# Moving the per-quad max transpose two score tiles later, with new ring positions and `max_done` counts on the sync, tensor and vector engines

A Trainium2 kernel in raw Bass, reviewed for correctness before it was run.

## The reference

~~~python
import numpy as np
import jax
import jax.numpy as jnp
def _softmax(x, axis=-1):
    return jax.nn.softmax(x, axis=axis)
def _gelu(x):
    return jax.nn.gelu(x, approximate=True)
def _silu(x):
    return jax.nn.silu(x)
def _sigmoid(x):
    return jax.nn.sigmoid(x)
def _layernorm(x, axis=-1, eps=1e-05):
    m = jnp.mean(x, axis=axis, keepdims=True)
    v = jnp.var(x, axis=axis, keepdims=True)
    return (x - m) / jnp.sqrt(v + eps)
def _scatter_add(tgt, idx, src, axis=0):
    return tgt.at[idx].add(src)
def _segment_sum(src, seg, n):
    return jax.ops.segment_sum(src, seg, n)
kernel_name = 'mk_xattn_ffn_d1_seqx_r4_b64dce'
def setup_inputs(seed: int=0):
    np.random.seed(seed)
    _w = jnp.asarray
    def _rec_inputs():
        import jax
        import jax.numpy as jnp
        _rk = jax.random.key(seed)
        x = -0.0002928 + 1 * jax.random.normal(jax.random.fold_in(_rk, 1), (8, 512, 256), jnp.float32)
        _lenS = 512 - jax.random.randint(jax.random.fold_in(_rk, 7), (8,), 0, max(1, 512 // 4) + 1, jnp.int32)
        _lenS2 = 512 - jax.random.randint(jax.random.fold_in(_rk, 8), (8,), 0, max(1, 512 // 4) + 1, jnp.int32)
        _ctx_1024P = jax.random.normal(jax.random.fold_in(_rk, 11), (8, 16, 256), jnp.float32)
        _ctx_1024c = jax.random.dirichlet(jax.random.fold_in(_rk, 511), 0.3 * jnp.ones((16,), jnp.float32), (8, 512))
        _ctx_1024t = jnp.einsum('bsk,bkd->bsd', _ctx_1024c, _ctx_1024P)
        _ctx_1024t = _ctx_1024t * jax.lax.rsqrt(jnp.mean(jnp.square(_ctx_1024t)) + 1e-12) * 0.953939
        ctx_1024 = -1.39393e-06 + 0.999914 * (_ctx_1024t + 0.3 * jax.random.normal(jax.random.fold_in(_rk, 611), (8, 512, 256), jnp.float32))
        return (x, ctx_1024)
    x, ctx_1024 = _rec_inputs()
    def _L0_xattn_setup():
        import jax, jax.numpy as jnp
        import numpy as np
        import math
        NUM_HEADS = 16
        SIZE = 256
        HEAD_SIZE = SIZE // NUM_HEADS
        B, S = (2, 512)
        def _split_heads(x):
            b, s, _ = x.shape
            return x.reshape(b, s, NUM_HEADS, HEAD_SIZE).transpose(0, 2, 1, 3)
        key = jax.random.key(seed)
        ks = jax.random.split(key, 11)
        sc = 1.0 / math.sqrt(SIZE)
        inp = {'q': jax.random.normal(ks[0], (B, S, SIZE), dtype=jnp.float32), 'k': jax.random.normal(ks[1], (B, S, SIZE), dtype=jnp.float32), 'v': jax.random.normal(ks[2], (B, S, SIZE), dtype=jnp.float32), 'Wq': jax.random.normal(ks[3], (SIZE, SIZE), dtype=jnp.float32) * sc, 'bq': jax.random.normal(ks[4], (SIZE,), dtype=jnp.float32) * sc, 'Wk': jax.random.normal(ks[5], (SIZE, SIZE), dtype=jnp.float32) * sc, 'bk': jax.random.normal(ks[6], (SIZE,), dtype=jnp.float32) * sc, 'Wv': jax.random.normal(ks[7], (SIZE, SIZE), dtype=jnp.float32) * sc, 'bv': jax.random.normal(ks[8], (SIZE,), dtype=jnp.float32) * sc, 'Wo': jax.random.normal(ks[9], (SIZE, SIZE), dtype=jnp.float32) * sc, 'bo': jax.random.normal(ks[10], (SIZE,), dtype=jnp.float32) * sc}
        return inp
    _L0_xattn_all = _L0_xattn_setup()
    _L0_xattn_in = {k: v for k, v in _L0_xattn_all.items() if k in ('Wq', 'bq', 'Wk', 'bk', 'Wv', 'bv', 'Wo', 'bo')}
    del _L0_xattn_all
    def _L0_ffn_setup():
        import jax, jax.numpy as jnp
        import numpy as np
        NUM_GEMMS = 8
        HIDDEN = 256
        INTER = 1024
        key = jax.random.key(seed)
        k_x, k_w1, k_b1, k_w2, k_b2 = jax.random.split(key, 5)
        x = jax.random.normal(k_x, (8, 512, HIDDEN), dtype=jnp.float32)
        s1 = 1.0 / np.sqrt(HIDDEN)
        s2 = 1.0 / np.sqrt(INTER)
        W1 = jax.random.uniform(k_w1, (NUM_GEMMS, INTER, HIDDEN), jnp.float32, -s1, s1)
        b1 = jax.random.uniform(k_b1, (NUM_GEMMS, INTER), jnp.float32, -s1, s1)
        W2 = jax.random.uniform(k_w2, (NUM_GEMMS, HIDDEN, INTER), jnp.float32, -s2, s2)
        b2 = jax.random.uniform(k_b2, (NUM_GEMMS, HIDDEN), jnp.float32, -s2, s2)
        return {'x': x, 'W1': W1, 'b1': b1, 'W2': W2, 'b2': b2}
    _L0_ffn_all = _L0_ffn_setup()
    _L0_ffn_in = {k: v for k, v in _L0_ffn_all.items() if k in ('W1', 'b1', 'W2', 'b2')}
    del _L0_ffn_all
    return {'x': x, 'ctx_1024': ctx_1024, 'L0_xattn_Wq': _L0_xattn_in['Wq'], 'L0_xattn_bq': _L0_xattn_in['bq'], 'L0_xattn_Wk': _L0_xattn_in['Wk'], 'L0_xattn_bk': _L0_xattn_in['bk'], 'L0_xattn_Wv': _L0_xattn_in['Wv'], 'L0_xattn_bv': _L0_xattn_in['bv'], 'L0_xattn_Wo': _L0_xattn_in['Wo'], 'L0_xattn_bo': _L0_xattn_in['bo'], 'L0_ffn_W1': _L0_ffn_in['W1'], 'L0_ffn_b1': _L0_ffn_in['b1'], 'L0_ffn_W2': _L0_ffn_in['W2'], 'L0_ffn_b2': _L0_ffn_in['b2']}
def reference(x, ctx_1024, L0_xattn_Wq, L0_xattn_bq, L0_xattn_Wk, L0_xattn_bk, L0_xattn_Wv, L0_xattn_bv, L0_xattn_Wo, L0_xattn_bo, L0_ffn_W1, L0_ffn_b1, L0_ffn_W2, L0_ffn_b2):
    import jax
    import jax.numpy as jnp
    def _L0_xattn_ref(q, k, v, Wq, bq, Wk, bk, Wv, bv, Wo, bo):
        import jax, jax.numpy as jnp
        import numpy as np
        import math
        NUM_HEADS = 16
        SIZE = 256
        HEAD_SIZE = SIZE // NUM_HEADS
        B, S = (2, 512)
        def _split_heads(x):
            b, s, _ = x.shape
            return x.reshape(b, s, NUM_HEADS, HEAD_SIZE).transpose(0, 2, 1, 3)
        qh = _split_heads(q @ Wq.T + bq) / math.sqrt(HEAD_SIZE)
        kh = _split_heads(k @ Wk.T + bk)
        vh = _split_heads(v @ Wv.T + bv)
        scores = jnp.einsum('bhqd,bhkd->bhqk', qh, kh)
        attn = jax.nn.softmax(scores, axis=-1)
        ctx = jnp.einsum('bhqk,bhkd->bhqd', attn, vh)
        ctx = ctx.transpose(0, 2, 1, 3).reshape(q.shape[0], -1, SIZE)
        return ctx @ Wo.T + bo
    def _L0_ffn_ref(x, W1, b1, W2, b2):
        import jax, jax.numpy as jnp
        import numpy as np
        NUM_GEMMS = 8
        HIDDEN = 256
        INTER = 1024
        orig_shape = x.shape
        token_num = int(np.prod(orig_shape[:-1]))
        m = token_num // NUM_GEMMS
        xg = x.reshape(NUM_GEMMS, m, HIDDEN)
        h1 = jnp.einsum('gmh,goh->gmo', xg, W1) + b1[:, None, :]
        h2 = jnp.einsum('gmo,gho->gmh', h1, W2) + b2[:, None, :]
        return h2.reshape(orig_shape)
    x = x + _L0_xattn_ref(_layernorm(x, axis=-1), ctx_1024, ctx_1024, L0_xattn_Wq, L0_xattn_bq, L0_xattn_Wk, L0_xattn_bk, L0_xattn_Wv, L0_xattn_bv, L0_xattn_Wo, L0_xattn_bo)
    x = x + _L0_ffn_ref(_layernorm(x, axis=-1), L0_ffn_W1, L0_ffn_b1, L0_ffn_W2, L0_ffn_b2)
    return x
_drawn_inputs = setup_inputs
def setup_inputs(seed=0):
    import zlib
    import numpy as np
    out = dict(_drawn_inputs(seed))
    spreads = {}
    factors = {'L0_xattn_bq': 4.595, 'L0_xattn_bk': 8.0, 'L0_ffn_b1': 3.302, 'L0_ffn_b2': 3.791}
    for name, (base, spread) in spreads.items():
        noise = np.random.default_rng([zlib.crc32(name.encode()), seed]).standard_normal(out[name].shape)
        drawn = base * np.exp(spread * noise) if base else spread * noise
        out[name] = jnp.asarray(drawn.astype(out[name].dtype))
    for name, factor in factors.items():
        out[name] = (out[name] * factor).astype(out[name].dtype)
    return out
~~~

## The kernel before

This version passed the check below.

Parts that the change does not touch are left out, as marked.

~~~python
from contextlib import ExitStack
import concourse.bass as bass
from concourse import mybir
F32 = mybir.dt.float32
F32R = mybir.dt.float32r
ALU = mybir.AluOpType
ACT = mybir.ActivationFunctionType
AX = mybir.AxisListType
P = 128
B = 8
S = 512
D = 256
H = 16
HD = D // H
INTER = 1024
C = S // P
F = D // P
OC = INTER // P
QUADS = H // 4
UNITS = QUADS * 16
LEAD = 28
FIRST_LEAD = 26
EPS = 1e-5
SCALE = float(HD) ** -0.5
SLOTS = ((0, 0), (1, 0), (0, 1))
HALF = 64
KN, KS = HALF - 1, HALF
PAIRS = H // 2
NATS = 3
LAST = B - 1
B2_STEPS = 11
WQ, WK, WV, WO = range(4)
ST_HEADS = ((0, 0), (0, 1), (1, 0), (1, 1))
NAT_HEADS = ((0, 1), (0, 0), (1, 1), (1, 0))
STACKS = 2 * len(SLOTS) * 16
QK_ORDER = ((1, 0), (1, 1), (0, 0), (0, 1))
QK_BANKS = (0, 1, 0, 1)
FIRST_BANKS = (0, 1, 4, 5)
RING = UNITS + QUADS
STEPS = ((0, 0), (0, 1), (1, 0), (1, 1))
XT_UNITS = (1, 2)
K_UNITS = (5, 6, 8, 9)
Q_UNITS = (12, 13, 15, 16)
WO_UNITS = (20, 21, 23, 24)
V_UNITS = (28, 29, 31, 32)
YT_UNITS = (36, 37)
Z_UNITS = (40, 41, 43, 44)
B2_UNIT = 50
W21_UNITS = ({50: (0,), 51: (1,), 52: (2,), 53: (3, 4), 54: (5,), 55: (6,), 56: (7,)},
             {57: (0, 1), 58: (2,), 59: (3,), 60: (4,), 61: (5, 6), 62: (7,)})
LAST_ST = 42
LAST_WO_BANKS = (4, 5, 6, 1)
LAST_SUMS_BANK, LAST_INV_BANK = 2, 3
LAST_YT_BANKS = (4, 5)
LAST_Z_BANKS = (0, 3, 7, 2)
def xattn_ffn(nc, x, ctxT, wqT, bq, wkT, bk, wvT, bv, woT, bo, w1, b1, w2T, b2, out):
    with ExitStack() as stack:
        def sb(name, shape, dt=F32):
            return stack.enter_context(nc.sbuf_tensor(name, shape, dt))
        def pb(name):
            return stack.enter_context(nc.psum_tensor(name, [P, S], F32))
        def sem(name):
            return stack.enter_context(nc.semaphore(name))
# ... lines 64 to 94 left out
        vs = sb("vs", [P, C, H, 32])
        neg_max = sb("neg_max", [P, 2, P])
        max_hi = sb("max_hi", [16, P], F32R)
        probs = [sb(f"probs{i}", [P, 4, S]) for i in range(2)]
        even_ctx = sb("even_ctx", [P, S])
# ... lines 100 to 116 left out
        inv_dram = nc.dram_tensor("inv_dram", (4, 2, S), F32, kind="Internal").ap()
# ... lines 118 to 141 left out
        pv_done = sem("pv_done")
        maxT_done = sem("maxT_done")
        maxT_half = sem("maxT_half")
        xT_done = sem("xT_done")
        qk_done = sem("qk_done")
# ... lines 147 to 167 left out
        w21_ready = sem("w21_ready")
        max_done = sem("max_done")
        lo_ready = sem("lo_ready")
        v_ready = sem("v_ready")
# ... lines 172 to 181 left out
        attn_ready = sem("attn_ready")
        ctx_ready = sem("ctx_ready")
        y_loaded = sem("y_loaded")
        xbo_ready = sem("xbo_ready")
        yb_ready = sem("yb_ready")
        b2_step = sem("b2_step")
        b2_part_ready = sem("b2_part_ready")
        last_even = sem("last_even")
        last_comb = sem("last_comb")
        last_sums = sem("last_sums")
        last_recip = sem("last_recip")
        last_inv = sem("last_inv")
        last_attn = sem("last_attn")
        last_wo = sem("last_wo")
        last_y = sem("last_y")
        last_norm = sem("last_norm")
        last_z = sem("last_z")
        passed = {e.engine: sem(f"passed_{n}") for e, n in
                  ((nc.sync, "sp"), (nc.vector, "dve"), (nc.gpsimd, "pool"), (nc.tensor, "pe"))}
        def at_nat(n):
            return n + n // 16
        def at_maxT(g):
            return 17 * g + 16
        def ring(at):
            return nat_bank[at % NATS]
        def st_of(u, prep):
            return (st_bank + nat_bank)[u % 3] if not prep and u >= LAST_ST else st_bank[u % 2]
        def nats_of(b, u, post, prep):
            if not post and FIRST_LEAD + 2 * u < u + LEAD:
                return [(b, FIRST_LEAD + 2 * u + i) for i in range(2)]
            n = u + LEAD
            if n < UNITS:
                return [(b, n)]
            return [(b + 1, n - UNITS)] if prep else []
        def maxT_of(b, u, prep):
            n = u + LEAD
            if n % 16 or (n > UNITS and not prep):
                return None
            return (b, n // 16 - 1) if n <= UNITS else (b + 1, (n - UNITS) // 16 - 1)
        CONSTS_QK = 4 * 16
        CONSTS = 4 * 16
        def wait(eng, s, value):
            if not (isinstance(value, int) and value <= 0):
                eng.wait_ge(s, value)
        def wait_apart(eng, s, value):
            wait(eng, s, value)
            if not isinstance(value, int):
                eng.sem_inc(passed[eng.engine], 1)
        def turns(eng, turn):
            turn(0, False, True, True)
            turn(1, True, True, True)
            with eng.Fori(2, B - 2) as b:
                turn(b, True, True, True)
            turn(B - 2, True, True, False)
            turn(B - 1, True, False, False)
        block = stack.enter_context(nc.Block())
        @block.sync
        def _(sp):
            def load_x(b):
                sp.dma_start(x_in[:, :, :], x[b].rearrange("(p c) d -> p c d", c=C)).then_inc(x_loaded, 16)
            def load_ctx(b):
                sp.dma_start(ctx_in[:, :, :], ctxT[b].rearrange("f p s -> p f s")).then_inc(ctx_loaded, 16)
            def load_y(b):
                wait_apart(sp, stored, 32 * b)
                sp.dma_start(y[:, :, :], x[b].rearrange("(p c) d -> p c d", c=C)).then_inc(y_loaded, 16)
            def load_ffn(b):
                sp.dma_start(w1_in[:, :, :], w1[b].rearrange("(p o) d -> p o d", o=OC)).then_inc(ffn_loaded, 16)
                sp.dma_start(w2_in[:, :, :], w2T[b].rearrange("(p o) d -> p o d", o=OC)).then_inc(ffn_loaded, 16)
                sp.dma_start(b1_in[:, :], b1[b].rearrange("(p o) -> p o", o=OC)).then_inc(ffn_loaded, 16)
                sp.dma_start(b2_in[:, :], b2[b].rearrange("(a d) -> a d", a=1)).then_inc(ffn_loaded, 16)
            def stack_quad(b, g):
                wait_apart(sp, st_done, UNITS * (b - 1) + 16 * g + 16)
                rows = slice(64 * (g % 2), 64 * (g % 2) + 64)
                for which, dst in ((1, ks), (0, qs)):
                    wait_apart(sp, lo_ready, 4 * b + QK_ORDER.index((which, g // 2)) + 1)
                    for s, halves in enumerate(SLOTS):
                        src = (hi, lo)[halves[which]]
                        sp.dma_start(dst[s:P:4, 2 * g:2 * g + 2, :].bitcast(F32),
                                     src[rows, which, g // 2, :].bitcast(F32)).then_inc(stacked[g], 16)
            def store_max(b, g):
                wait_apart(sp, max_done, RING * b + at_maxT(g) + 1)
                wait_apart(sp, st_done, UNITS * (b - 1) + 16 * g + 16)
                dst = qs[KN:P:HALF, 2 * g:2 * g + 2, :].bitcast(F32)
                sp.dma_start(dst.rearrange("a h (c t) -> a (h c) t", c=C),
                             max_hi[:, :].bitcast(F32)).then_inc(max_rows, 16)
            def store_out(b, half):
                wait_apart(sp, out_ready, 2 * b + half + 1)
                sp.dma_start(out[b].rearrange("(p c) d -> p c d", c=C)[:, 2 * half:2 * half + 2, :],
                             y[:, 2 * half:2 * half + 2, :]).then_inc(stored, 16)
            def gather_sums(b, pair):
                n = 2 * b + pair
                wait_apart(sp, even_out, n + 1)
                wait_apart(sp, odd_copied, n + 1)
                wait_apart(sp, recip_ready, n)
                sp.dma_start(sums[0:64, :], even_sum[16:P:32, :]).then_inc(sums_in, 16)
                sp.dma_start(sums[64:P, :], odd_sum[0:P:32, :]).then_inc(sums_in, 16)
            def save_inverse(b, pair):
                n = 2 * b + pair
                wait_apart(sp, recip_ready, n + 1)
                wait_apart(sp, inv_ready, 16 * n)
                for t in range(2):
# ... lines 283 to 291 left out
            def turn(b, post, prep, load):
                if post:
                    gather_sums(b - 1, 1)
                store_max(b, 1)
                if post:
                    stack_quad(b, 3)
                if load:
                    wait_apart(sp, norm_ready[0], 4 * (b + 2))
                    load_x(b + 2)
                if post:
                    save_inverse(b - 1, 1)
                    spread_inverse(b - 1, 1)
                    wait_apart(sp, w21_done, 2 * b)
                    wait_apart(sp, b2_part_ready, b)
                    load_ffn(b)
                store_max(b, 2)
                if prep:
                    stack_quad(b + 1, 0)
                if load:
                    wait_apart(sp, ctx_ready, b + 2)
                    load_ctx(b + 2)
                if prep:
                    stack_quad(b + 1, 1)
                gather_sums(b, 0)
                store_max(b, 3)
                save_inverse(b, 0)
                spread_inverse(b, 0)
                if post:
                    store_out(b - 1, 0)
                    store_out(b - 1, 1)
                if prep:
                    stack_quad(b + 1, 2)
                load_y(b)
                if prep:
                    store_max(b + 1, 0)
            def load_w(which, src, done):
                sp.dma_start(w_in[:, which], src.rearrange("(f p) d -> p f d", p=P)).then_inc(done, 16)
            load_x(0)
            load_ctx(0)
            load_w(WK, wkT, const_qk)
            sp.dma_start(bqk[:, 1, :], bk).then_inc(const_qk, 16)
            load_w(WQ, wqT, const_qk)
            sp.dma_start(bq_in[:, :], bq).then_inc(const_qk, 16)
            load_w(WV, wvT, const_in)
            sp.dma_start(bv_all[:, 0, :], bv.partition_broadcast(P)).then_inc(const_in, 16)
# ... lines 337 to 342 left out
            for g in range(QUADS):
# ... lines 344 to 348 left out
                if g == 3:
                    store_max(0, 0)
                stack_quad(0, g)
            turns(sp, turn)
            store_out(LAST, 0)
            store_out(LAST, 1)
            sp.wait_ge(stored, 32 * B)
        @block.tensor
        def _(pe):
            mm = nc.tensor.matmul
            def stay_warm(n, bank):
                for _ in range(n):
                    mm(misc[bank][:, 0:P], ones[:, :], ident[:, :], start=True, stop=True)
            def nat(b, n):
                g, c, (jj, jp) = n // 16, n % 16 // 4, NAT_HEADS[n % 4]
                rows = slice(HALF * jp, HALF * jp + KN)
                if n % 16 == 0:
                    wait(pe, stacked[g], STACKS * (b + 1))
                at = at_nat(n)
                wait(pe, max_done, RING * b + {0: -1, 1: 0, 2: -2}.get(at, at - 2))
                mm(ring(at)[:, :], qs[rows, 2 * g + jj, c * P:(c + 1) * P], ks[rows, 2 * g + jj, :],
                   start=True, stop=True).then_inc(nat_done, 1)
            def maxT(b, g, rows):
                at = at_maxT(g)
                wait_apart(pe, max_done, RING * b + at)
                cols = slice(rows.start, rows.stop)
                return nc.tensor.transpose(ring(at)[:, cols],
                                           neg_max[rows, g % 2, :], ident[rows, cols])
            def st(b, u, prep):
                g, kc, (jj, jp) = u // 16, u % 16 // 4, ST_HEADS[u % 4]
                rows = slice(HALF * jp, HALF * jp + KS)
                if u % 16 == 0:
                    wait(pe, max_rows, 16 * (4 * b + g + 1))
                wait(pe, exp_done, UNITS * b + u - (2 if not prep and u >= LAST_ST + 2 else 1))
                mm(st_of(u, prep)[:, :], ks[rows, 2 * g + jj, kc * P:(kc + 1) * P], qs[rows, 2 * g + jj, :],
                   start=True, stop=True).then_inc(st_done, 1)
            def pv(b, n):
                g, kc = n // 4, n % 4
                if kc == 0:
                    wait(pe, v_stacked, 4 * b + g + 1)
                    pair = 2 * b + g // 2
                    if g % 2:
                        wait(pe, even_out, pair + 1)
                    else:
                        wait(pe, odd_out, pair)
                wait(pe, exp_done, UNITS * b + 4 * n + 4)
                for j in range(4):
                    last = mm(pv_bank[32 * j:32 * j + 32, :], vs[:, kc, 4 * g + j, :],
                              probs[n % 2][:, j, :], start=(kc == 0), stop=(kc == 3),
                              tile_position=(0, 32 * j), skip_group_check=True)
                last.then_inc(pv_done, 1)
            def product(dst, left, right, start=True, stop=True):
                for n, (i, j) in enumerate(((0, 0), (1, 0), (0, 1))):
                    last = mm(dst, left[i], right[j], start=start and n == 0, stop=stop and n == 2)
                return last
            def halves(pair, *index):
                return [t[index] for t in pair]
            ALL = slice(None)
            TILES = (slice(0, HALF), slice(HALF, P))
            TERMS = ((0, 0), (1, 0), (0, 1))
            def order(phase):
                return (0, 1) if phase == 0 else (1, 0)
            def crossed(job, count, phase):
                if phase == 1:
# ... lines 413 to 418 left out
            def transposed(phase, job, done):
                for c in range(C):
                    for t in order(phase):
                        f, rows = t ^ phase, TILES[t]
                        last = nc.tensor.transpose(misc[f][:, c * P + HALF * t:c * P + HALF * t + HALF],
                                                   normed[rows, c, f * P:(f + 1) * P], ident[rows, rows])
                        if c == C - 1:
                            last.then_inc(done if phase else half_done[job], 1)
            def xT(b, f, bank):
                wait(pe, norm_ready[0], 4 * b + 4)
                transposeT(bank, f, xT_done)
            def qk(b, i, bank, f):
                which, m = QK_ORDER[i]
                src, w = ((normedT_hi, normedT_lo), WQ) if which == 0 else ((ctx_hi, ctx_lo), WK)
                last = product(misc[bank][:, :], halves((w_hi, w_lo), ALL, w, f, slice(m * P, (m + 1) * P)),
                               halves(src, ALL, f, ALL), start=(f == 0), stop=(f == F - 1))
                if f == F - 1:
                    last.then_inc(qk_done, 1)
            def qk_step(which, phase, f):
                src, w = ((normedT_hi, normedT_lo), WQ) if which == 0 else ((ctx_hi, ctx_lo), WK)
                for n, (i, j) in enumerate(TERMS):
                    for t in order(phase):
                        m, rows = t ^ phase, TILES[t]
                        last = mm(misc[m][:, :], (w_hi, w_lo)[i][rows, w, f, m * P:(m + 1) * P], src[j][rows, f, :],
                                  start=(phase == 0 and f == 0 and n == 0), stop=(phase == 1 and f == F - 1 and n == 2))
                        if f == F - 1 and n == 2:
                            last.then_inc(qk_done if phase else half_done["qk"[which]], 1)
            def rows_step(job, lefts, rights, phase, s, done):
                top = 2 * len(lefts) - 2
                for f in range(F):
                    for n, (i, j) in enumerate(TERMS[:top + 1]):
                        for t in order(phase):
                            half, rows = t ^ phase, TILES[t]
                            c = 2 * half + s
                            last = mm(misc[half][:, s * D:(s + 1) * D], lefts[i][rows, f, c * P:(c + 1) * P],
                                      rights[j](rows, f), start=(phase == 0 and s == 0 and f == 0 and n == 0),
                                      stop=(phase == 1 and s == 1 and f == F - 1 and n == top), skip_group_check=True)
                            if s == 1 and f == F - 1 and n == top:
                                last.then_inc(done if phase else half_done[job], 1)
            def weight(w):
                return [lambda rows, f, part=part: part[rows, w, f, :] for part in (w_hi, w_lo)]
            def merged():
                return [lambda rows, f: w21[rows, f, :]]
            def v(b, c, bank):
                for f in range(F):
# ... lines 464 to 468 left out
            def wo_part(dst, c, f):
                return mm(dst, attnT[:, f, c * P:(c + 1) * P], wo_in[:, f, :], start=(f == 0), stop=(f == F - 1))
            def b2sum(b):
                wait(pe, b2_part_ready, b + 1)
                mm(misc[0][:, D:2 * D], ones[:, :], b2_part[:, 0, :], start=True, stop=False,
                   skip_group_check=True).then_inc(b2_done, 1)
            def z_part(dst, c, f, start):
                return mm(dst, yT_in[:, f, c * P:(c + 1) * P], w21[:, f, :], start=start, stop=(f == F - 1))
            def w21_part(n, bank):
                f, o = n // OC, n % OC
# ... lines 479 to 482 left out
            def w21_step(phase, o, b2):
                for t in order(phase):
                    f, rows = t ^ phase, TILES[t]
                    last = mm(misc[f][:, 0:D], w1_in[rows, o, f * P:(f + 1) * P], w2_in[rows, o, :],
                              start=(phase == 0 and o == 0 and not (b2 and f == 0)),
                              stop=(phase == 1 and o == OC - 1), skip_group_check=True)
                    if o == OC - 1:
                        last.then_inc(w21_done if phase else half_done["w21"], 1)
            def jobs(b, u, post, prep):
                if prep and u in XT_UNITS:
                    phase = XT_UNITS.index(u)
                    if phase == 0:
                        wait(pe, w21_ready, b if post else 1)
                        wait(pe, b2_ready, b if post else 0)
                        wait_apart(pe, norm_ready[0], 4 * b + 8)
                    crossed("xT", 2 * b + 2, phase)
# ... lines 499 to 515 left out
                if post and u in WO_UNITS:
                    phase, half = STEPS[WO_UNITS.index(u)]
                    if u == WO_UNITS[0]:
                        wait(pe, w21_ready, b)
                        wait(pe, b2_ready, b)
                        wait(pe, raw_ready[0], 2 * b + 2 if prep else 0)
                        wait(pe, attn_ready, 2 * b)
                    if half == 0:
                        crossed("wo", 2 * b, phase)
                    rows_step("wo", (attnT,), [lambda rows, f: wo_in[rows, f, :]], phase, half, wo_done)
                if prep and u in V_UNITS:
                    phase, half = STEPS[V_UNITS.index(u)]
                    if u == V_UNITS[0]:
                        wait(pe, y_ready, 2 * b if post else 0)
                        wait(pe, raw_ready[0], 2 * b + 2)
                    if half == 0:
                        crossed("v", 2 * b + 2, phase)
                    rows_step("v", (ctx_hi, ctx_lo), weight(WV), phase, half, v_done)
                if post and u in YT_UNITS:
                    phase = YT_UNITS.index(u)
                    if phase == 0:
                        wait(pe, v_ready, 2 * b + 4 if prep else 0)
                        wait(pe, y_ready, 2 * b)
                        wait_apart(pe, norm_ready[1], 4 * b)
                    crossed("yT", 2 * b, phase)
                    transposed(phase, "yT", yT_done)
                if post and u in Z_UNITS:
                    phase, half = STEPS[Z_UNITS.index(u)]
                    if u == Z_UNITS[0]:
                        wait(pe, yT_ready, 2 * b)
                        wait(pe, w21_ready, b)
                    if half == 0:
                        crossed("z", 2 * b, phase)
                    rows_step("z", (yT_in,), merged(), phase, half, z_done)
                for phase in range(2):
                    for o in W21_UNITS[phase].get(u, ()) if post else ():
                        if phase == 0 and o == 0:
                            wait(pe, out_ready, 2 * b)
                            wait(pe, ffn_loaded, 64 * (b + 1))
                        if o == 0:
                            crossed("w21", 2 * b, phase)
                        w21_step(phase, o, prep)
            def turn(b, post, prep, load):
                for u in range(UNITS):
                    turned = maxT_of(b, u, prep)
                    if turned:
                        maxT(*turned, TILES[1]).then_inc(maxT_half, 1)
                    st(b, u, prep)
                    for row, n in nats_of(b, u, post, prep):
                        nat(row, n)
                    if turned:
                        wait_apart(pe, maxT_half, 4 * turned[0] + turned[1])
                        maxT(*turned, TILES[0]).then_inc(maxT_done, 1)
                    if u % 4 == 2:
                        if prep and u == B2_UNIT:
                            wait(pe, out_ready, 2 * b if post else 0)
                            wait(pe, v_ready, 2 * b + 4)
                            b2sum(b)
                        if u > 4:
                            pv(b, u // 4 - 1)
                        elif post:
                            pv(b - 1, 15)
                    jobs(b, u, post, prep)
            pe.wait_ge(pool_set, 3)
            pe.wait_ge(dve_set, 1)
            stay_warm(24, 7)
            pe.wait_ge(ctx_ready, 1)
            pe.wait_ge(w_ready, 1)
            for f in range(F):
                qk(0, 0, FIRST_BANKS[0], f)
            xT(0, 0, 2)
            xT(0, 1, 3)
            for f in range(F):
                qk(0, 1, FIRST_BANKS[1], f)
            pe.wait_ge(xT_ready, 2)
            pe.wait_ge(w_ready, 2)
            for i in (2, 3):
                for f in range(F):
                    qk(0, i, FIRST_BANKS[i], f)
            pe.wait_ge(w_ready, 3)
            for c in range(C):
                v(0, c, 6 + c // 2)
            pe.wait_ge(lo_ready, 4)
            pe.wait_ge(dve_set, 5)
            pe.wait_ge(v_ready, 2)
            for n in range(FIRST_LEAD):
                if n == 16:
                    maxT(0, 0, slice(0, P)).then_inc(maxT_done, 1)
                nat(0, n)
                if n == 0:
                    pe.wait_ge(ffn_loaded, 64)
                if n < F * OC:
                    w21_part(n, n // OC)
            pe.wait_ge(rows_set, 2)
            pe.wait_ge(ones_in, 16)
            turns(pe, turn)
            pv(LAST, 15)
            pe.wait_ge(last_comb, 1)
            pe.wait_ge(exp_done, UNITS * B)
            for c in range(C):
                last = mm(misc[LAST_SUMS_BANK][:, 8 * c:8 * c + 8], odd_sum[:, c * P:(c + 1) * P],
                          pick[:, :, :].rearrange("p j t -> p (j t)"), start=True, stop=True)
            last.then_inc(last_sums, 1)
            pe.wait_ge(attn_ready, 2 * LAST + 1)
            pe.wait_ge(max_done, RING * B)
            pe.wait_ge(out_ready, 2 * LAST)
            pe.wait_ge(w21_ready, B)
            for c in range(C):
                wo_part(misc[LAST_WO_BANKS[c]][:, 0:D], c, 0)
            pe.wait_ge(last_recip, 1)
            for c in range(C):
                last = mm(misc[LAST_INV_BANK][:, c * P:(c + 1) * P],
                          even_sum[:, c * P:(c + 1) * P], ident[:, :], start=True, stop=True)
            last.then_inc(last_inv, 1)
            pe.wait_ge(odd_out, 2 * B)
            stay_warm(10, 7)
            pe.wait_ge(last_attn, 1)
            for c in range(C):
                wo_part(misc[LAST_WO_BANKS[c]][:, 0:D], c, 1).then_inc(last_wo, 1)
            pe.wait_ge(b2_part_ready, B)
            for c in range(C):
                mm(misc[LAST_Z_BANKS[c]][:, 0:D], ones[:, :], b2_part[:, 0, :], start=True, stop=False)
            pe.wait_ge(last_y, C)
            stay_warm(15, LAST_YT_BANKS[0])
            pe.wait_ge(norm_ready[1], 4 * LAST + 1)
# ... lines 641 to 651 left out
        def _(act):
# ... lines 653 to 718 left out
            def turn(b, post, prep, load):
                for u in range(UNITS):
# ... lines 721 to 733 left out
                    if post:
                        if u == 31:
                            wait(act, xT_done, 2 * (b + 2) if prep else 0)
                            wait(act, yT_done, 2 * (b - 1))
                        if u in (31, 32):
# ... lines 739 to 745 left out
                    if load:
                        if u == 56:
                            wait(act, yT_done, 2 * b if post else 0)
                            wait(act, xT_done, 2 * (b + 2))
                        if u in (56, 57):
# ... lines 751 to 777 left out
            act.wait_ge(w_ready, 3)
            act.wait_ge(ctx_loaded, 32)
            ctx_split(1)
            act.wait_ge(xT_done, 2)
            normalise(0, 1, x_in, 0, C)
            turns(act, turn)
            act.wait_ge(yT_done, 2 * LAST)
            normalise(1, LAST, y, 3, C)
            yT_copy(LAST, 0, LAST_YT_BANKS[0])
        @block.vector
        def _(dve):
            def row_max(b, n):
                g = n // 16
                wait(dve, nat_done, UNITS * b + n + 1)
                if n % 16 == 0:
                    wait(dve, maxT_done, 4 * b + g - 1)
                jj, jp = NAT_HEADS[n % 4]
                col = 8 * jp + 4 * jj + n % 16 // 4
                dve.tensor_reduce(neg_max[:, g % 2, col:col + 1], ring(at_nat(n))[:, :], AX.X, ALU.max,
                                  negate=True).then_inc(max_done, 1)
            def max_row(b, g):
                wait(dve, maxT_done, 4 * b + g + 1)
                wait(dve, max_rows, 16 * (4 * b + g))
                dve.tensor_copy(max_hi[:, :], ring(at_maxT(g))[0:16, 0:P]).then_inc(max_done, 1)
            def statistics(which, b, src, c0, c1):
                wait(dve, aggr_done[which], 4 * b)
                for c in range(c0, c1):
                    dve.bn_stats(stats[which][:, c, :], src[:, c, :]).then_inc(stat_done[which], 1)
            def aggregate(which, b):
                wait(dve, stat_done[which], 4 * b + 4)
                wait_apart(dve, norm_ready[which], 4 * b)
                for c in range(C):
                    dve.bn_aggr(mean_var[which][:, c, :], stats[which][:, c, :]).then_inc(aggr_done[which], 1)
            def lo_half(b, i, bank):
                which, m = QK_ORDER[i]
                wait(dve, hi_ready, 4 * b + i + 1)
                dve.scalar_tensor_tensor(lo[:, which, m, :], misc[bank][:, :], bqk[:, which, m:m + 1],
                                         hi[:, which, m, :].bitcast(F32), ALU.add,
                                         ALU.subtract).then_inc(lo_ready, 1)
            def rest(dst, src, hi_part, done):
                dve.tensor_tensor(dst, src, hi_part.bitcast(F32), ALU.subtract).then_inc(done, 1)
            def xT_rest(b, f, bank):
                wait(dve, xT_hi, 2 * b + f + 1)
                wait(dve, qk_done, 4 * b)
# ... lines 822 to 835 left out
            def w_rest(w):
                wait(dve, w_hi_ready, (WK, WQ, WV).index(w) + 1)
                dve.scalar_tensor_tensor(w_lo[:, w], w_in[:, w], SCALE if w == WQ else 1.0,
                                         w_hi[:, w].bitcast(F32), ALU.mult, ALU.subtract).then_inc(w_ready, 1)
            def v_copy(b, half, bank):
# ... lines 841 to 855 left out
                wait_apart(dve, inv_saved, 32 * n)
                dve.reciprocal(inv_small[:, :], sums[:, :]).then_inc(recip_ready, 1)
            def y_half(b, half, bank):
                wait(dve, wo_done, 2 * b + 2)
                wait(dve, xbo_ready, b + 1)
                dve.tensor_tensor(y[:, 2 * half:2 * half + 2, :],
                                  misc[bank][:, :].rearrange("p (c d) -> p c d", c=2),
                                  y[:, 2 * half:2 * half + 2, :], ALU.add).then_inc(y_ready, 1)
                wait(dve, y_ready, 2 * b + half + 1)
                statistics(1, b, y, 2 * half, 2 * half + 2)
            def out_half(b, half, bank):
                wait(dve, z_done, 2 * b + 2)
                wait(dve, yb_ready, b + 1)
                dve.tensor_tensor(y[:, 2 * half:2 * half + 2, :],
                                  misc[bank][:, :].rearrange("p (c d) -> p c d", c=2),
                                  y[:, 2 * half:2 * half + 2, :], ALU.add).then_inc(out_ready, 1)
            def turn(b, post, prep, load):
                for u in range(UNITS):
                    turned = maxT_of(b, u, prep)
                    if turned:
                        max_row(*turned)
                    for row, n in nats_of(b, u, post, prep):
                        row_max(row, n)
                    if prep and u == XT_UNITS[-1]:
                        xT_move(b + 1, 1)
                    if post and u == 3:
                        odd_quad(b - 1, 1)
                    if prep and u == K_UNITS[-1]:
                        qk_move(b + 1, 1, 0)
                    if post and u == 10:
                        invert(b - 1, 1)
                    if prep and u == Q_UNITS[-1]:
                        qk_move(b + 1, 0, 0)
                    if post:
                        if u in (24, 25):
                            y_half(b - 1, u - 24, u - 24)
                        if u == 26:
                            aggregate(1, b - 1)
                    if prep and u in (32, 33):
                        v_copy(b + 1, u - 32, u - 32)
                    if u == 35:
# ... lines 897 to 910 left out
            dve.memset(ones[:, :], 1.0).then_inc(dve_set, 1)
            dve.memset(neg_max[:, :, :], 0.0)
            dve.memset(ks[:, :, :].bitcast(F32), 0.0).then_inc(dve_set, 1)
            dve.wait_ge(pool_set, 3)
# ... lines 915 to 920 left out
            dve.tensor_copy(pick[:, :, 0], halves[:, 1, :, 0])
            dve.tensor_copy(pick[:, :, 1], halves[:, 0, :, 0]).then_inc(dve_set, 1)
            w_rest(WK)
            dve.wait_ge(ctx_hi_ready, 1)
            rest(ctx_lo[:, :, :], ctx_in[:, :, :], ctx_hi[:, :, :], ctx_ready)
            w_rest(WQ)
            dve.wait_ge(act_set, 1)
            lo_half(0, 0, FIRST_BANKS[0])
            for f in range(F):
                xT_rest(0, f, 2 + f)
            lo_half(0, 1, FIRST_BANKS[1])
            w_rest(WV)
            lo_half(0, 2, FIRST_BANKS[2])
            lo_half(0, 3, FIRST_BANKS[3])
            v_copy(0, 0, 6)
            v_copy(0, 1, 7)
            dve.wait_ge(x_loaded, 32)
            statistics(0, 1, x_in, 0, 4)
            aggregate(0, 1)
            for n in range(FIRST_LEAD):
                if n == 16:
                    max_row(0, 0)
                row_max(0, n)
            turns(dve, turn)
            dve.wait_ge(pv_done, 16 * B)
            dve.wait_ge(last_even, 1)
            dve.scalar_tensor_tensor(odd_sum[:, :], pv_bank[:, :], half_lo[:, 0:1], odd_sum[:, :],
                                     ALU.mult, ALU.add).then_inc(last_comb, 1)
            dve.wait_ge(even_masked, 2 * B)
            dve.wait_ge(attn_ready, 2 * LAST + 1)
            dve.scalar_tensor_tensor(pair_ctx[:, :], pv_bank[:, :], half_hi[:, 0:1], even_ctx[:, :],
                                     ALU.mult, ALU.add).then_inc(odd_out, 1)
            dve.wait_ge(last_sums, 1)
            dve.wait_ge(inv_saved, 32 * (2 * LAST + 1))
            dve.reciprocal(inv_small[:, :], misc[LAST_SUMS_BANK][:, 0:32]).then_inc(recip_ready, 1)
            dve.wait_ge(recip_ready, 2 * B)
            dve.tensor_copy(even_sum[:, :].rearrange("p (k i) -> p k i", i=HD),
                            inv_small[:, :].unsqueeze(2).to_broadcast([P, 32, HD])).then_inc(last_recip, 1)
            dve.wait_ge(last_inv, 1)
            dve.wait_ge(odd_out, 2 * B)
            dve.wait_ge(wo_done, 2 * LAST)
            dve.tensor_tensor(attnT[:, 1, :], pair_ctx[:, :], misc[LAST_INV_BANK][:, :],
                              ALU.mult).then_inc(last_attn, 1)
# ... lines 964 to 985 left out
        def _(pool):
# ... lines 987 to 1017 left out
            def v_stack(b, g):
                wait(pool, v_ready, 2 * b + 2)
                wait_apart(pool, pv_done, 16 * (b - 1) + 4 * g + 4)
                at = 16 * (g % 2)
                pool.tensor_copy(vs[:, :, 4 * g:4 * g + 4, at:at + 16],
                                 v_nat[:, :, 64 * g:64 * g + 64].rearrange("p c (h d) -> p c h d", h=4))\
                    .then_inc(v_stacked, 1)
# ... lines 1025 to 1108 left out
def kernel(**inputs):
# ... lines 1110 to 1113 left out
    def by_quad(w):
        heads = w.reshape((2, 2, 2, 2, HD) + w.shape[1:])
        return np.moveaxis(heads, 2, 4).reshape(w.shape)
    wo_rows = a["L0_xattn_Wo"].T.reshape(2, 2, 4, HD, D).transpose(0, 2, 1, 3, 4).reshape(D, D)
    arrays = {
# ... lines 1119 to 1135 left out
    args = [nc.dram_tensor(k, v.shape, mybir.dt.from_np(v.dtype), kind="ExternalInput").ap()
            for k, v in arrays.items()]
    args.append(nc.dram_tensor("out", (B, S, D), F32, kind="ExternalOutput").ap())
    xattn_ffn(nc, *args)
    r = run_bass_kernel_spmd(nc, [arrays], core_ids=[0])
    return r.results[0]["out"]
~~~

## The change

Each quad's running maxima are transposed on the tensor engine, copied out by the vector engine and stored as an extra row of `qs`. The change issues that transpose two `nat` products after the quad ends (`TURN_AFTER = 2`), so the tensor engine has other work while the last `row_max` reductions finish. Ring positions are renumbered: quad 3's transpose takes position 2 of the next row's ring. A small `memset` fills that position for row 0, and the last row, which has no following row, uses position 0.

~~~diff
--- before.py
+++ after.py
@@ -36,8 +36,9 @@
 QK_ORDER = ((1, 0), (1, 1), (0, 0), (0, 1))
 QK_BANKS = (0, 1, 0, 1)
 FIRST_BANKS = (0, 1, 4, 5)
 RING = UNITS + QUADS
+TURN_AFTER = 2
 STEPS = ((0, 0), (0, 1), (1, 0), (1, 1))
 XT_UNITS = (1, 2)
 K_UNITS = (5, 6, 8, 9)
 Q_UNITS = (12, 13, 15, 16)
@@ -198,11 +199,11 @@
         last_z = sem("last_z")
         passed = {e.engine: sem(f"passed_{n}") for e, n in
                   ((nc.sync, "sp"), (nc.vector, "dve"), (nc.gpsimd, "pool"), (nc.tensor, "pe"))}
         def at_nat(n):
-            return n + n // 16
-        def at_maxT(g):
-            return 17 * g + 16
+            return n + (n + 16 - TURN_AFTER) // 16
+        def at_maxT(g, prep):
+            return 17 * ((g + 1) % 4) + (TURN_AFTER if prep or g < 3 else 0)
         def ring(at):
             return nat_bank[at % NATS]
         def st_of(u, prep):
             return (st_bank + nat_bank)[u % 3] if not prep and u >= LAST_ST else st_bank[u % 2]
@@ -213,9 +214,9 @@
             if n < UNITS:
                 return [(b, n)]
             return [(b + 1, n - UNITS)] if prep else []
         def maxT_of(b, u, prep):
-            n = u + LEAD
+            n = u + LEAD - TURN_AFTER
             if n % 16 or (n > UNITS and not prep):
                 return None
             return (b, n // 16 - 1) if n <= UNITS else (b + 1, (n - UNITS) // 16 - 1)
         CONSTS_QK = 4 * 16
@@ -257,10 +258,10 @@
                     for s, halves in enumerate(SLOTS):
                         src = (hi, lo)[halves[which]]
                         sp.dma_start(dst[s:P:4, 2 * g:2 * g + 2, :].bitcast(F32),
                                      src[rows, which, g // 2, :].bitcast(F32)).then_inc(stacked[g], 16)
-            def store_max(b, g):
-                wait_apart(sp, max_done, RING * b + at_maxT(g) + 1)
+            def store_max(b, g, prep=True):
+                wait_apart(sp, max_done, RING * (b + g // 3) + at_maxT(g, prep) + 1)
                 wait_apart(sp, st_done, UNITS * (b - 1) + 16 * g + 16)
                 dst = qs[KN:P:HALF, 2 * g:2 * g + 2, :].bitcast(F32)
                 sp.dma_start(dst.rearrange("a h (c t) -> a (h c) t", c=C),
                              max_hi[:, :].bitcast(F32)).then_inc(max_rows, 16)
@@ -312,9 +313,9 @@
                     load_ctx(b + 2)
                 if prep:
                     stack_quad(b + 1, 1)
                 gather_sums(b, 0)
-                store_max(b, 3)
+                store_max(b, 3, prep)
                 save_inverse(b, 0)
                 spread_inverse(b, 0)
                 if post:
                     store_out(b - 1, 0)
@@ -367,11 +368,11 @@
                 at = at_nat(n)
                 wait(pe, max_done, RING * b + {0: -1, 1: 0, 2: -2}.get(at, at - 2))
                 mm(ring(at)[:, :], qs[rows, 2 * g + jj, c * P:(c + 1) * P], ks[rows, 2 * g + jj, :],
                    start=True, stop=True).then_inc(nat_done, 1)
-            def maxT(b, g, rows):
-                at = at_maxT(g)
-                wait_apart(pe, max_done, RING * b + at)
+            def maxT(b, g, rows, prep=True):
+                at = at_maxT(g, prep)
+                wait_apart(pe, max_done, RING * (b + g // 3) + (at - TURN_AFTER if prep or g < 3 else 0))
                 cols = slice(rows.start, rows.stop)
                 return nc.tensor.transpose(ring(at)[:, cols],
                                            neg_max[rows, g % 2, :], ident[rows, cols])
             def st(b, u, prep):
@@ -558,15 +559,15 @@
             def turn(b, post, prep, load):
                 for u in range(UNITS):
                     turned = maxT_of(b, u, prep)
                     if turned:
-                        maxT(*turned, TILES[1]).then_inc(maxT_half, 1)
+                        maxT(*turned, TILES[1], prep).then_inc(maxT_half, 1)
                     st(b, u, prep)
                     for row, n in nats_of(b, u, post, prep):
                         nat(row, n)
                     if turned:
                         wait_apart(pe, maxT_half, 4 * turned[0] + turned[1])
-                        maxT(*turned, TILES[0]).then_inc(maxT_done, 1)
+                        maxT(*turned, TILES[0], prep).then_inc(maxT_done, 1)
                     if u % 4 == 2:
                         if prep and u == B2_UNIT:
                             wait(pe, out_ready, 2 * b if post else 0)
                             wait(pe, v_ready, 2 * b + 4)
@@ -598,9 +599,9 @@
             pe.wait_ge(lo_ready, 4)
             pe.wait_ge(dve_set, 5)
             pe.wait_ge(v_ready, 2)
             for n in range(FIRST_LEAD):
-                if n == 16:
+                if n == 16 + TURN_AFTER:
                     maxT(0, 0, slice(0, P)).then_inc(maxT_done, 1)
                 nat(0, n)
                 if n == 0:
                     pe.wait_ge(ffn_loaded, 64)
@@ -616,9 +617,9 @@
                 last = mm(misc[LAST_SUMS_BANK][:, 8 * c:8 * c + 8], odd_sum[:, c * P:(c + 1) * P],
                           pick[:, :, :].rearrange("p j t -> p (j t)"), start=True, stop=True)
             last.then_inc(last_sums, 1)
             pe.wait_ge(attn_ready, 2 * LAST + 1)
-            pe.wait_ge(max_done, RING * B)
+            pe.wait_ge(max_done, RING * B + 1)
             pe.wait_ge(out_ready, 2 * LAST)
             pe.wait_ge(w21_ready, B)
             for c in range(C):
                 wo_part(misc[LAST_WO_BANKS[c]][:, 0:D], c, 0)
@@ -794,12 +795,12 @@
                 jj, jp = NAT_HEADS[n % 4]
                 col = 8 * jp + 4 * jj + n % 16 // 4
                 dve.tensor_reduce(neg_max[:, g % 2, col:col + 1], ring(at_nat(n))[:, :], AX.X, ALU.max,
                                   negate=True).then_inc(max_done, 1)
-            def max_row(b, g):
+            def max_row(b, g, prep=True):
                 wait(dve, maxT_done, 4 * b + g + 1)
                 wait(dve, max_rows, 16 * (4 * b + g))
-                dve.tensor_copy(max_hi[:, :], ring(at_maxT(g))[0:16, 0:P]).then_inc(max_done, 1)
+                dve.tensor_copy(max_hi[:, :], ring(at_maxT(g, prep))[0:16, 0:P]).then_inc(max_done, 1)
             def statistics(which, b, src, c0, c1):
                 wait(dve, aggr_done[which], 4 * b)
                 for c in range(c0, c1):
                     dve.bn_stats(stats[which][:, c, :], src[:, c, :]).then_inc(stat_done[which], 1)
@@ -872,9 +873,9 @@
             def turn(b, post, prep, load):
                 for u in range(UNITS):
                     turned = maxT_of(b, u, prep)
                     if turned:
-                        max_row(*turned)
+                        max_row(*turned, prep)
                     for row, n in nats_of(b, u, post, prep):
                         row_max(row, n)
                     if prep and u == XT_UNITS[-1]:
                         xT_move(b + 1, 1)
@@ -937,10 +938,12 @@
             dve.wait_ge(x_loaded, 32)
             statistics(0, 1, x_in, 0, 4)
             aggregate(0, 1)
             for n in range(FIRST_LEAD):
-                if n == 16:
+                if n == 16 + TURN_AFTER:
                     max_row(0, 0)
+                if n == TURN_AFTER:
+                    dve.memset(neg_max[:, 1, P - 1:P], 0.0).then_inc(max_done, 1)
                 row_max(0, n)
             turns(dve, turn)
             dve.wait_ge(pv_done, 16 * B)
             dve.wait_ge(last_even, 1)
~~~

## The check

The check is the build for the chip, then a run in the instruction-level simulator with its race detector on. The run must end, and the outputs must be finite and agree with the reference within bounds. The ways it can end:

A. it passes
B. a data race: two accesses to the same memory (SBUF, PSUM or DRAM) that nothing orders, a PSUM bank conflict among them
C. a semaphore race: a wait that different increments can meet, or an increment or clear that is not ordered with a wait and can change what the wait sees
D. deadlock or hang: instructions wait on each other for ever, whether the build finds the cycle, the simulator stops, or the run times out
E. NaN or inf turns up in an output or on the way
F. wrong values: finite, but they differ from the reference by more than the check allows
G. a read of memory that was never written or still holds another tile's data, or an access out of bounds
H. the build refuses the kernel: no space, an operand or instruction that the hardware rules do not allow, or a check of the builder such as low-precision accumulation
I. the chip stops the program with an error

## The review, before the run

**Ring positions.** `at_nat` now gives 0, 1, 3..18, 20..35, 37..52 and 54..67. `at_maxT` gives 19, 36 and 53, plus 2 of the next row for quad 3. These tile 0..67 exactly.

**Increments of `max_done`.** In row 0, `row_max` adds 64, the new memset adds one as position 2, and quads 0 to 2 add three, giving 68. Each later row gets position 2 from the previous row's quad 3. The last `max_row` makes the total 545, which matches `pe.wait_ge(max_done, RING * B + 1)` and `store_max(b, 3, prep)`.

**Program order.** `maxT_of` fires at u = 6, 22, 38 and 54, just before nats 34, 50, (b+1, 2) and (b+1, 18). DVE order therefore matches the positions. The prologue also agrees: memset before n = 2, `max_row(0, 0)` before n = 18.

**Data for the transpose.** Position 19 waits for 17, so positions 0..16 are done, and nat 15 sits at 16. Positions 36 and 53 wait for 34 and 51, covering nats 31 and 47. Quad 3 waits for `RING * (b + 1)`, which covers nat 63 at 67. Safe.

**Bank reuse in the steady state.**
- Positions 19, 36 and 53 reuse the banks of 16, 33 and 50, all covered.
- Position 2 reuses the bank of 65, covered.
- Nat position 5 waits for count 3, so the copy at position 2 is finished.
- Positions 0 and 1 follow 66 and 67 with waits -1 and 0. Safe.

**`neg_max` and `max_hi`.** The next quad's two early reductions use the other index of `neg_max`. The `maxT_done` wait at `n % 16 == 0` still covers the quad two back. `max_hi` is guarded by `max_rows`. The memset touches spare column 127 before `maxT(0, 1)` can read it.

**Deadlock.** In a turn, `nat` at position 37 waits only for 35, so it does not need the transpose whose second half follows it. The stores move two units later but still precede `st` at u = 16, 32, 48 and the next 0. No cycle found.

**Last row, quad 3: least trusted.** With `prep` false, `at_maxT(3, False)` is 0, so the transpose at u = 38 lands in `nat_bank[0]`. Before the change it was position 67, hence `nat_bank[1]`.

From `LAST_ST = 42`, `st_of` returns `(st_bank + nat_bank)[u % 3]`. With two score banks, u = 44 (44 % 3 = 2) selects `nat_bank[0]`. The old version was safe: PE had waited at u = 36 for position 66, and the transpose used another bank.

Now DVE's `tensor_copy(max_hi, ring(0)[0:16, 0:P])` reads `nat_bank[0]`, and PE overwrites it at `st(LAST, 44)`. The PE waits between u = 38 and u = 44 include these:
- `exp_done` up to 64·7 + 42, from ACT, which the visible code does not tie to this copy.
- `maxT_half`, PE's own.
- For `pv(8)`: `v_stacked`, and `odd_out` ≥ 15, which by the unit pattern comes from DVE at u = 35.
- For z: `w21_ready` and `yT_ready`. The DVE share of the latter, by the pattern of the other moves, belongs to u = 37, ahead of `max_row` at u = 38.

None proves that the copy has run. The first wait that does is `max_rows` at u = 48, through `store_max(LAST, 3)`. The tail wait for 545 is later still.

In simulated time the copy probably wins by several units, so values would be right, but nothing orders the two accesses. The Trainium skill's "PSUM — Partial Sum Buffer" page says engines must be kept apart by bank and quadrant. A hidden ACT or DVE line could supply an edge; none is visible.

**Shapes, dtypes and numerics.** Unchanged.

Chances: A 0.20, B 0.70, C 0.03, D 0.03, E 0.005, F 0.02, G 0.005, H 0.005, I 0.005.

Forecast: B.

## The result

The version failed with a data race.

~~~text
PsumBankConflict: PSUM bank conflict (core 0): PE WRITE(nat0) and the earlier DVE READ(nat0) both use PSUM bank 2, partitions 0-31, and nothing orders them: the earlier instruction is DVE instruction #781 and engine PE is only synchronized with DVE instructions through #780. Two engines may not access one 2048-byte PSUM bank within the same 32-partition quadrant at the same time, reads included and whether or not their bytes overlap (here partitions 0-15 on DVE and 0-127 on PE): the bank is one single-ported RAM per partition and the hardware does not arbitrate. On trn2 the NEFF runs to completion and NRT reports TRAINIUM_NC_ERROR_TYPE_PSUM_COLLISION (NRT_EXEC_COMPLETED_WITH_ERR, code 1004), a colliding read can return corrupted data and a colliding Activation or DVE write is mostly dropped; measured for every pairing of a PE write, an Activation read or write and a DVE read or write in one block, clean across quadrants and across banks. Order the two with a semaphore wait, or put them on different banks. (neuron-cc's scheduler fences such pairs, in a pass concourse does not run; Tile serializes the accesses to each PSUM bank.)
Prior Instruction I-6367 : DVE TensorCopy wait:S[max_rows]>=496 out=[dt.float32r@max_hi_set:[[128, 16], [1, 128]]] in=[dt.float32@nat0_set:[[512, 16], [1, 128]]]  update:S[max_done]++1
Current Instruction I-3712 :  PE Matmult wait:S[exp_done]>=490 out=[dt.float32@nat0_set:[[512, 128], [1, 512]]] in=[dt.float32r@qs_set+2048:[[4096, 64], [1, 512]], dt.float32r@ks_set+2432:[[4096, 64], [1, 128]]] start_tensor_calc=True stop_tensor_calc=True tile_size=(64, 128) tile_position=(0, 0)  update:S[st_done]++1
Prior Instruction Traceback:
  File 
~~~

## The repair

A later version passed the same check. Against the failing version:

~~~diff
--- before.py
+++ after.py
@@ -197,18 +197,20 @@
         last_y = sem("last_y")
         last_norm = sem("last_norm")
         last_z = sem("last_z")
         passed = {e.engine: sem(f"passed_{n}") for e, n in
                   ((nc.sync, "sp"), (nc.vector, "dve"), (nc.gpsimd, "pool"), (nc.tensor, "pe"))}
         def at_nat(n):
             return n + (n + 16 - TURN_AFTER) // 16
         def at_maxT(g, prep):
             return 17 * ((g + 1) % 4) + (TURN_AFTER if prep or g < 3 else 0)
+        def bank_of_maxT(g, prep):
+            return nat_bank[at_maxT(g, prep) % NATS if prep or g < 3 else 1]
         def ring(at):
             return nat_bank[at % NATS]
         def st_of(u, prep):
             return (st_bank + nat_bank)[u % 3] if not prep and u >= LAST_ST else st_bank[u % 2]
         def nats_of(b, u, post, prep):
             if not post and FIRST_LEAD + 2 * u < u + LEAD:
                 return [(b, FIRST_LEAD + 2 * u + i) for i in range(2)]
             n = u + LEAD
             if n < UNITS:
@@ -367,19 +369,19 @@
                     wait(pe, stacked[g], STACKS * (b + 1))
                 at = at_nat(n)
                 wait(pe, max_done, RING * b + {0: -1, 1: 0, 2: -2}.get(at, at - 2))
                 mm(ring(at)[:, :], qs[rows, 2 * g + jj, c * P:(c + 1) * P], ks[rows, 2 * g + jj, :],
                    start=True, stop=True).then_inc(nat_done, 1)
             def maxT(b, g, rows, prep=True):
                 at = at_maxT(g, prep)
                 wait_apart(pe, max_done, RING * (b + g // 3) + (at - TURN_AFTER if prep or g < 3 else 0))
                 cols = slice(rows.start, rows.stop)
-                return nc.tensor.transpose(ring(at)[:, cols],
+                return nc.tensor.transpose(bank_of_maxT(g, prep)[:, cols],
                                            neg_max[rows, g % 2, :], ident[rows, cols])
             def st(b, u, prep):
                 g, kc, (jj, jp) = u // 16, u % 16 // 4, ST_HEADS[u % 4]
                 rows = slice(HALF * jp, HALF * jp + KS)
                 if u % 16 == 0:
                     wait(pe, max_rows, 16 * (4 * b + g + 1))
                 wait(pe, exp_done, UNITS * b + u - (2 if not prep and u >= LAST_ST + 2 else 1))
                 mm(st_of(u, prep)[:, :], ks[rows, 2 * g + jj, kc * P:(kc + 1) * P], qs[rows, 2 * g + jj, :],
                    start=True, stop=True).then_inc(st_done, 1)
@@ -793,19 +795,19 @@
                 if n % 16 == 0:
                     wait(dve, maxT_done, 4 * b + g - 1)
                 jj, jp = NAT_HEADS[n % 4]
                 col = 8 * jp + 4 * jj + n % 16 // 4
                 dve.tensor_reduce(neg_max[:, g % 2, col:col + 1], ring(at_nat(n))[:, :], AX.X, ALU.max,
                                   negate=True).then_inc(max_done, 1)
             def max_row(b, g, prep=True):
                 wait(dve, maxT_done, 4 * b + g + 1)
                 wait(dve, max_rows, 16 * (4 * b + g))
-                dve.tensor_copy(max_hi[:, :], ring(at_maxT(g, prep))[0:16, 0:P]).then_inc(max_done, 1)
+                dve.tensor_copy(max_hi[:, :], bank_of_maxT(g, prep)[0:16, 0:P]).then_inc(max_done, 1)
             def statistics(which, b, src, c0, c1):
                 wait(dve, aggr_done[which], 4 * b)
                 for c in range(c0, c1):
                     dve.bn_stats(stats[which][:, c, :], src[:, c, :]).then_inc(stat_done[which], 1)
             def aggregate(which, b):
                 wait(dve, stat_done[which], 4 * b + 4)
                 wait_apart(dve, norm_ready[which], 4 * b)
                 for c in range(C):
                     dve.bn_aggr(mean_var[which][:, c, :], stats[which][:, c, :]).then_inc(aggr_done[which], 1)
~~~

## Which parts matter

Each of these was run through the same check:

- only the part of the repair at lines 206 to 206 (from `def ring(at):`) of the failing version: failed with a data race, as before
- the repair without its part at lines 376 to 376 (from `return nc.tensor.transpose(ring(at)[:, cols],`) of the failing version: passed the check
- the repair without its part at lines 802 to 802 (from `dve.tensor_copy(max_hi[:, :], ring(at_maxT(g, prep))[0:16, 0:P]).then_`) of the failing version: failed with a data race, as before

## Why

**The fault.** For the last row's last quad, `at_maxT(3, False)` is `17 * ((3 + 1) % 4) + 0 = 0`. `maxT` then transposes into `ring(0)`, and `dve.tensor_copy(max_hi[:, :], ring(at_maxT(g, prep))[0:16, 0:P])` reads it. Both use `nat_bank[0]`, which the tool calls nat0. Before the change the position was 17·3 + 16 = 67, and 67 % 3 = 1 gave `nat_bank[1]`.

From `LAST_ST = 42` in the last row, scores use `(st_bank + nat_bank)[u % 3]`, whose index 2 is `nat_bank[0]`.

**The two instructions.** The DVE copy waits for `max_rows` ≥ 496 = 16·(4·7 + 3), so it is `max_row(7, 3)`. It is issued at u = 38, where 38 + 28 − 2 = 64.

The PE matmul waits for `exp_done` ≥ 490. Both u = 43 (448 + 42) and u = 44 (448 + 44 − 2) ask for that value, but only 44 % 3 = 2 selects nat0. The operand offsets agree: u = 44 has g = 2, kc = 3 and head (0, 0), giving `qs` offset 4·512 = 2048 and `ks` offset 2048 + 3·128 = 2432, as printed.

**The missing order.** The copy raises `max_done` to 68·8 + 1 = 545. `store_max(7, 3, prep)` waits for 545, and its DMA brings `max_rows` to 512. PE asks for 512 only at `st` u = 48, and for 545 itself only in the tail. At u = 44 PE waits for `exp_done`, which does not follow the copy. The tool finds PE synchronized through DVE #780, one instruction short of the copy, #781. `st` u = 47 uses the same bank (47 % 3 = 2), also before u = 48. Which wait carries #780 is not shown.

**The repair.** `bank_of_maxT` returns `nat_bank[1]` when `prep` is false and g is 3. The score rotation never reaches that bank. Its last user is nat 63 at position 67, and `maxT` waits for `max_done` ≥ 544, which covers that reduction. The tail waits for 545. This moves the copy off the reused bank, so it cures the race and does not merely hide it.

**Which lines matter.** The runs separate them:
- The helper alone is never called, and the race stays.
- Without the `tensor_copy` line, the copy still reads nat0, and the race stays.
- Without the transpose line, the check passes. The copy line, with the helper it calls, therefore removes the race.

The transpose line is not needed for the check, but it is needed for the meaning. Without it the maxima go to nat0 while the copy reads nat1, which still holds nat 63's raw scores.

A likely reason that this passes is that the copied row is a per-query shift added before the exponential. A finite shift cancels in the softmax if no exponential overflows and the sums do not underflow. The lines that set the matching row of `ks` are left out, so this is inferred. A passing check therefore does not prove that the transpose and the copy name the same bank.

The evidence does not settle whether the two accesses overlapped in simulated time, nor what values the failing version would have produced. An alternative is a PE wait for `max_done` ≥ 545 before `st` u = 44 (not run).

## On a chip

It could do harm: the Trainium skill's page "PSUM — Partial Sum Buffer" says that two engines on one bank and quadrant at once raise `PSUM_COLLISION`, the run ends with status 1004, and a colliding read can return wrong data. That needs the copy to be late enough to meet the matmul, which no run above shows. The corrupted data would be the row of maxima, and its effect on the output is not shown.

## The review in hindsight

The review was right in both letter and place. The deciding step was to evaluate the special case instead of the steady state: "With `prep` false, `at_maxT(3, False)` is 0, so the transpose at u = 38 lands in `nat_bank[0]`". It then set this beside the other user of that bank: "u = 44 (44 % 3 = 2) selects `nat_bank[0]`".

It next listed PE waits between u = 38 and u = 44 and found that the first one to prove the copy is `max_rows` at u = 48. The tool named the same copy and the same matmul.

Its hedge that a hidden ACT or DVE line could supply an edge was fair, since those lines are left out. Its guess that the DVE work behind `yT_ready` comes ahead of the copy is consistent with the tool's #780, but nothing printed confirms it.

## What to carry to other kernels

When ring positions are renumbered, evaluate the new bank index for the first and last trips too, and list every other use of that bank there, such as a tail that borrows ring banks for another purpose. For each later access by another engine, in PSUM a read included, find a wait that cannot be met before the earlier access has completed; a wait that reaches only the instruction before it is not enough. When producer and consumer each compute a bank, check that both name the same one: the run that moved only the copy passed, although the transpose still wrote the other bank.
